# Gated state-space sequence mixer followed by a feed-forward layer, 2048 tokens

A Trainium2 kernel in raw Bass, and a series of changes to it. Each change is traced through the code, then its result is given.

The kernel runs 2048 tokens as eight blocks of 256, each cut into eight chunks of 32 steps, with one instruction stream per engine and hand-counted semaphores. For each block the tensor engine spreads coefficients into PSUM banks 0 to 3, the vector engine builds running products in `pd` and steps a two-component recursion in `Z` and `S`, and the scalar engine squares the projected rows into `sq` and copies them into `raw`. The rows in `raw` are then scaled by reciprocal norms carried as three bf16 parts in `rt3`, and `chunk_operands` turns them into the matmul operands `C`, `E` and `ET`, with the Pool engine doing three of the sums per half. Scores, chunk states, gating, output projection and residual of one block overlap the recursion of the next. Many buffers share bytes (`ET` and `GM` in `raw`, `sq` in `C`, `rt_hi` and `rt_mid` in `VR`), so per-block counts such as `EC`, `RT` and `REC` order much of the reuse.

## The inputs

The reference program's inputs, by name, type and shape:

~~~text
L0_attn_x: float32 [1, 2048, 128]
L0_attn_W_in: float32 [576, 128]
L0_attn_dw_weight: float32 [256, 4]
L0_attn_dw_bias: float32 [256]
L0_attn_W_bc: float32 [4096, 256]
L0_attn_W_out: float32 [128, 256]
L0_attn_skip: float32 [256]
L0_attn_A_log: float32 [32, 32]
L0_attn_dt_bias: float32 [32]
L0_ffn_W1: float32 [512, 128]
L0_ffn_b1: float32 [512]
L0_ffn_W2: float32 [128, 512]
L0_ffn_b2: float32 [128]
L0_ffn_scale: float32 []
~~~

## The kernel

This version passes the check below. Parts that the changes do not touch are left out, as marked.

~~~python
from contextlib import ExitStack
import numpy as np
import concourse.bass as bass
from concourse import mybir
F32 = mybir.dt.float32
BF16 = mybir.dt.bfloat16
ALU = mybir.AluOpType
ACT = mybir.ActivationFunctionType
P = 128
T = 2048
DM = 128
DI = 256
NH = 32
NS = 32
DH = DI // NH
KC = 4
FF = 512
L = 32
TB = 256
NB = T // TB
CH = TB // L
G = NH // 4
GC = G * CH
HG = GC // 2
TT = T // P
NQ = 4
U = G * TB
LN_EPS = 1e-5
NORM_EPS = 1e-8
DT_MIN, DT_MAX, K_MAX = 1e-4, 0.1, 0.5
FG = 4
FT = T // FG
def mixer_kernel(nc, a):
    with ExitStack() as ctx:
        def sb(name, shape, dt=F32):
            return ctx.enter_context(nc.sbuf_tensor(name, shape, dt))
        def sem(name):
            return ctx.enter_context(nc.semaphore(name))
# ... lines 39 to 59 left out
        xt = sb("xt", [P, 2, DM])
        raw = sb("raw", [P, NQ, GC, L])
        x4b = sb("x4b", [3 * NH, TB], BF16)
        rt = sb("rt", [P, TB])
        rt3_all = sb("rt3", [P, NQ, TB], BF16)
        rt3 = rt3_all[0:3 * NH]
        pd = sb("pd", [P, GC, L + 1])
        pi = sb("pi", [P, GC, L + 1])
        bt = sb("bt", [P, GC, L + 1])
        alpha = sb("alpha", [P, GC, L])
        rec_t = sb("rec_t", [P, 2, 2, HG])
        Z = sb("Z", [P, 2, GC, L + 1])
        S = sb("S", [P, 2, GC, L + 1])
        E = sb("E", [P, 2, GC, L])
        C = sb("C", [P, 2, GC, L])
        VR = sb("VR", [P, 2, TB + KC - 1])
        V = sb("V", [P, 2, TB])
        GS = sb("GS", [P, 2, TB])
        YG = sb("YG", [P, 2, TB])
        carry = sb("carry", [P, 2, G, DH])
        ub = sb("ub", [P, GC, L])
        vb = sb("vb", [P, 2, 2, G, 4 * DH])
        VT = YG[:, :, :].rearrange("p a (c l) -> p a c l", l=L)
        psi_end = rt3_all[:, 0:2, :].rearrange("p q t -> p (q t)").bitcast(F32).rearrange(
            "p (i k g c) -> p i k g c", i=2, k=2, g=G)
        rt_hi = VR[:, 0, KC - 1:].bitcast(BF16)[:, 0:TB]
        rt_mid = VR[:, 0, KC - 1:].bitcast(BF16)[:, TB:2 * TB]
        raw_flat = raw[:, :].rearrange("p q a l -> p q (a l)")
        kraw = [raw_flat[:, 1, 512 * gh:512 * gh + 512].rearrange("p (a m) -> p a m", m=4 * DH) for gh in range(2)]
        st_t, st_z, st_s = (raw_flat[:, 1, 1024 + 128 * i:1152 + 128 * i].rearrange(
            "p (k g d) -> p k g d", k=2, g=G) for i in range(3))
        conv = raw_flat[:, 1, 1408:1920].rearrange("p (h t) -> p h t", h=2)
        kin = raw_flat[:, 2, 0:1024].rearrange("p (c k g d) -> p c k g d", c=CH, k=2, g=G)
        hist = raw_flat[:, 3, 0:1024].rearrange("p (c k g d) -> p c k g d", c=CH, k=2, g=G)
        st = [carry] + [hist[:, c] for c in range(1, CH)] + [carry]
        GM = raw[:, 0]
        ET = raw[:, 0:2]
        sq = C[:, 0].rearrange("p a b -> p (a b)").rearrange("p (k c) -> p k c", k=2)
        xT4 = raw[:, 0].rearrange("p a b -> p (a b)")
        xres = raw[:, 2].rearrange("p a b -> p (a b)")
        xsplit = [raw[:, 1].rearrange("p a b -> p (a b)").bitcast(BF16)[:, T * k:T * k + T] for k in range(2)]
        xsplit.append(raw[:, 3].rearrange("p a b -> p (a b)").bitcast(BF16)[:, 0:T])
        xin = E[:, 0].rearrange("p a b -> p (a b)").rearrange("p (i d) -> p i d", d=DM)
        par = C[:, :].rearrange("p a b c -> p (a b c)")[:, 0:TT * 4 * NH].rearrange("p (i k h) -> p i k h", k=4, h=NH)
        tmpf = C[:, :].rearrange("p a b c -> p (a b c)")[:, 2048:4096].rearrange("p (k i h) -> p k i h", k=4, h=NH)
        wv = w_bc[:, :, :].rearrange("p a b -> p (a b)")
        w1 = wv[:, 0:FF]
        w2 = wv[:, FF:2 * FF].rearrange("p (b o) -> p b o", b=4)
        b2b = wv[:, 1024:1152]
        b1 = wv[:, 1152:1156]
        scale = wv[:, 1156:1157]
        lt = wv[:, 1280:1280 + 16 * DM]
# ... lines 112 to 115 left out
        ps = ctx.enter_context(nc.psum_tensor("ps", [P, 8, 512], F32))
        psf = ps[:, :, :].rearrange("p b c -> p (b c)")
        def slot(gh):
            return psf[:, 1024 * gh:1024 * gh + 1024]
        def slot3(gh):
            return slot(gh).rearrange("p (a l) -> p a l", l=L)
# ... lines 122 to 150 left out
        root = sem("root")
        rt_step = sem("rt_step")
        rt3_ready = sem("rt3_ready")
        r_mm = sem("r_mm")
        normed = sem("normed")
        ec = sem("ec")
        ec_pool = sem("ec_pool")
        et_ready = sem("et_ready")
        psi_ready = sem("psi_ready")
# ... lines 160 to 172 left out
        out_mm = sem("out_mm")
        x1_ready = sem("x1_ready")
        ffn_w = sem("ffn_w")
        lt_moved = sem("lt_moved")
        fv = sem("fv")
        fa = sem("fa")
        fp = sem("fp")
        h_mm = sem("h_mm")
        h_ready = sem("h_ready")
        o_mm = sem("o_mm")
        o_step = sem("o_step")
        stored = sem("stored")
        REC = 2 * 2 * L
        EC = 22
        RT = 15
        ORDER = tuple((q, gh) for gh in range(2) for q in range(4))
        PRO_XN = 2 * TT + 2 + 1
        PRO_EXP = 2 * TT + 2 + TT + 3
        PRO_PAR = PRO_EXP + 21
        PRO_SPLIT = PRO_PAR + 4
        PRO_ACT = 1 + 4 + 3 + 4
        FV_XN = 4 + TT
        block = ctx.enter_context(nc.Block())
        loads = [(w_in, a["w_in"]), (coef, a["sel"]), (a_ch, a["A_ch"]), (band, a["band"]), (ident, a["ident"]),
                 (causal, a["causal"]), (conv_w, a["conv_w"]), (conv_b, a["conv_b"]), (skip, a["skip"]),
                 (w_out, a["w_out"])]
        NLOAD = len(loads) + 7
        @block.sync
        def _(sp):
            sp.dma_start(xin, a["x"].rearrange("(i p) d -> p i d", p=P)).then_inc(x_loaded, 16)
            for dst, src in loads:
# ... lines 204 to 222 left out
            def block_rows(b):
                sp.dma_start(x4[:, :], x4_blocks[b]).then_inc(x4_ready, 16)
                sp.dma_start(x4b[:, :], x4b_blocks[b]).then_inc(x4_ready, 16)
                sp.wait_ge(x_loaded, 16)
                sp.wait_ge(x1_ready, b + 1)
                sp.dma_start(xt[:, :, :], xtiles[b]).then_inc(xt_loaded, 16)
            block_rows(0)
            with sp.Fori(1, NB) as b:
                sp.wait_ge(x4_stored, 64)
                sp.wait_ge(rt_step, RT * b)
                block_rows(b)
            sp.wait_ge(w_mm, 8 * NB)
# ... lines 235 to 247 left out
        def _(pe):
            def d_rows(b):
                pe.wait_ge(x4_ready, 32 * b + 32)
                pe.wait_ge(normed, 8 * b)
                for gh in range(2):
                    for g4 in range(4):
                        g = 4 * gh + g4
                        mm = pe.matmul(slot(gh)[:, TB * g4:TB * g4 + TB], coef[:, P * g:P * g + P], x4[:, :],
                                       start=True, stop=True)
                    mm.then_inc(coef_mm, 1)
            def dt_rows(b):
                for gh in range(2):
                    pe.wait_ge(d_out, 2 * b + gh + 1)
                    for g4 in range(4):
                        g = 4 * gh + g4
                        mm = pe.matmul(slot(gh)[:, TB * g4:TB * g4 + TB], sel3[:, P * g:P * g + P], x4b[:, :],
                                       start=True, stop=True)
                    mm.then_inc(coef_mm, 1)
            def value_gate(b, k):
                if k or isinstance(b, int) and b == 0:
                    pe.wait_ge(gm_ready, 8 * b)
                else:
                    pe.wait_ge(vr_ready, b)
                for half in range(2):
                    col = DI * k + P * half
                    mm = pe.matmul(ps[:, 6 + k, TB * half:TB * half + TB], w_in[:, col:col + P],
                                   xnT[:, bass.ts(b, TB)], start=True, stop=True)
                mm.then_inc(val_mm, 1)
            def bc_products(b):
                def sums(k):
                    q, gh = k // 2, k % 2
                    pe.wait_ge(sq_ready, 8 * b + k + 1)
                    for g4 in range(4):
                        g = 4 * gh + g4
                        mm = pe.matmul(ps[32 * q:32 * q + 32, 4, 0:TB], band[:, 28 - 4 * g:60 - 4 * g],
                                       sq[:, k % 2, TB * g4:TB * g4 + TB], start=(g == 0), stop=(g == G - 1))
                    mm.then_inc(nrm_mm, 1)
# ... lines 285 to 300 left out
            def scales(b, between):
                pe.wait_ge(raw_ready, 8 * b + 8)
                for k, (q, gh) in enumerate(ORDER):
                    if k in (0, 2):
                        pe.wait_ge(rt3_ready, 8 * b + 2 * k + 4)
                        pe.wait_ge(rt_step, RT * b + (8 if k == 0 else RT))
                    if k == 6:
                        between()
                    if k >= 2:
                        pe.wait_ge(normed, 8 * b + k - 1)
                    for g4 in range(4):
                        g = 4 * gh + g4
                        mm = pe.matmul(slot(k % 2)[:, TB * g4:TB * g4 + TB], sel3[:, P * g:P * g + P], rt3[:, q, :],
                                       start=True, stop=True)
                    mm.then_inc(r_mm, 1)
            def scores(b, gh, between={}):
                nxt = b + 2 if not isinstance(b, int) or b + 1 < NB else NB
                pe.wait_ge(ec, EC * b + 11 * gh + 11)
                pe.wait_ge(ec_pool, 6 * b + 3 * gh + 3)
                pe.wait_ge(kraw_ready, 2 * b + gh + 1)
                if gh == 0:
                    pe.wait_ge(x1_ready, b + 1)
                    pe.wait_ge(vr_ready, nxt)
                    pe.wait_ge(gate_ready, b + 1)
                else:
                    pe.wait_ge(gm_ready, 8 * b + 4)
                pe.sem_inc(begun, 1)
                for m in range(HG // 4):
                    if m in between:
                        between[m](b + 1)
                    for r in range(4):
                        for comp in range(2):
                            for j in range(4):
                                bank = (j + r) % 4
                                gc = HG * gh + (HG // 4) * bank + m
                                rows = slice(32 * j, 32 * j + 32)
                                mm = pe.matmul(ps[rows, 4 + bank, L * m:L * m + L], E[rows, comp, gc, :],
                                               C[rows, comp, gc, :], start=(comp == 0), stop=(comp == 1))
                mm.then_inc(g_mm, 1)
            def chunk_inputs(b, gh):
# ... lines 341 to 347 left out
                for c in range(CH):
                    for comp in range(2):
                        for g4 in range(4):
                            gc = (4 * gh + g4) * CH + c
                            col = 4 * DH * (2 * c + comp)
                            mm = pe.matmul(ps[32 * g4:32 * g4 + 32, 4, col:col + 4 * DH], ET[:, comp, gc, :],
                                           ub[:, gc, :], start=True, stop=True)
                mm.then_inc(k_mm, 1)
            def outputs(b):
                pe.wait_ge(gm_ready, 8 * b + 8)
                for c in range(CH):
                    pe.wait_ge(vb_ready, 32 * b + 4 * c + 5)
                    for g in range(G):
                        gc = g * CH + c
                        out = ps[32 * (g % 4):32 * (g % 4) + 32, 4, (g // 4) * TB + c * L:(g // 4) * TB + c * L + L]
                        pe.matmul(out, ub[:, gc, :], GM[:, gc, :], start=True, stop=False)
                        pe.matmul(out, vb[:, c % 2, 0, g, :], C[:, 0, gc, :], start=False, stop=False)
                        mm = pe.matmul(out, vb[:, c % 2, 1, g, :], C[:, 1, gc, :], start=False, stop=True)
                    mm.then_inc(y_mm, 1)
            def projection(b):
                pe.wait_ge(yg_step, 3 * b + 3)
                for i in range(2):
                    for half in range(2):
                        mm = pe.matmul(ps[:, 5, DM * i:DM * i + DM], YG[:, half, P * i:P * i + P], w_out[:, half, :],
                                       start=(half == 0), stop=(half == 1))
                mm.then_inc(out_mm, 1)
# ... lines 374 to 387 left out
            def early(b):
                chunk_inputs(b, 0)
                value_gate(b + 1, 0)
# ... lines 391 to 422 left out
            pe.wait_ge(x1_ready, NB + 1)
            def token(t, lo=0, n=DM, step=1):
                return lt[0:1, (t - 1) * DM + lo:(t - 1) * DM + lo + (n - 1) * step + 1:step]
            for r in range(4):
# ... lines 427 to 432 left out
            def hidden(f):
                for hb in range(4):
                    pe.wait_ge(fa, f + 2)
                    pe.wait_ge(fv, FV_XN + 3)
                    k = 4 * f + hb
                    if k >= 2:
                        pe.wait_ge(h_ready, k - 1)
                    pe.matmul(ps[:, 6 + k % 2, :], w1[:, P * hb:P * hb + P], xn2T[:, FT * f:FT * f + FT],
                              start=True, stop=True).then_inc(h_mm, 1)
            def back(f):
                pe.wait_ge(h_ready, 4 * f + 4)
                if f >= 2:
                    pe.wait_ge(o_step, 2 * f - 3)
                for i in range(4):
                    for hb in range(4):
                        mm = pe.matmul(ps[:, 4 + f % 2, DM * i:DM * i + DM], hT[:, f % 2, hb, P * i:P * i + P],
                                       w2[:, hb, :], start=(hb == 0), stop=(hb == 3))
                mm.then_inc(o_mm, 1)
# ... lines 451 to 456 left out
        def _(act):
            def d_copies(b):
                for gh in range(2):
                    act.wait_ge(coef_mm, 4 * b + gh + 1)
                    if gh == 0:
                        act.wait_ge(rec_a, REC * b)
                    act.activation(bt[:, HG * gh:HG * gh + HG, 1:], slot3(gh), ACT.Copy).then_inc(d_out, 1)
            def inverse_products(b):
                act.wait_ge(pd_ready, b + 1)
                act.activation(bt[:, :, 1:], pd[:, :, 1:], ACT.Ln).then_inc(ln_ready, 1)
                act.wait_ge(ln_ready, b + 1)
                act.activation(pi[:, :, 1:], bt[:, :, 1:], ACT.Exp, scale=-1.0).then_inc(pi_ready, 1)
            def values(b, gh, j):
                if gh == 0 and j == 0:
                    act.wait_ge(ub_zero, 1)
                    act.wait_ge(vt_ready, b + 1)
                for g4 in range(4):
                    gc = (4 * gh + g4) * CH
                    act.activation(ub[32 * j:32 * j + 32, gc:gc + CH, DH * j:DH * j + DH],
                                   VT[32 * g4:32 * g4 + 32, gh, :, DH * j:DH * j + DH],
                                   ACT.Copy).then_inc(ub_ready, 1)
            def values_out(b):
                act.wait_ge(val_mm, 2 * b + 1)
                act.wait_ge(tail_ready, b + 1)
                if not isinstance(b, int):
                    act.wait_ge(rt_step, RT * b)
                act.activation(VR[:, :, KC - 1:], ps[:, 6, :].rearrange("p (h t) -> p h t", h=2),
                               ACT.Copy).then_inc(vr_ready, 1)
            def front(b):
                act.wait_ge(conv_step, 8 * b + 8)
                act.wait_ge(yg_step, 3 * b)
                for half in range(2):
                    act.activation(V[:, half, :], conv[:, half, :], ACT.Silu,
                                   bias=conv_b[:, half:half + 1]).then_inc(v_ready, 1)
                act.wait_ge(val_mm, 2 * b + 2)
                act.activation(GS[:, :, :], ps[:, 7, :].rearrange("p (h t) -> p h t", h=2),
                               ACT.Silu).then_inc(gate_ready, 1)
                for k in range(8):
                    q, gh = k // 2, k % 2
                    act.wait_ge(w_mm, 8 * b + k + 1)
                    if k >= 2:
                        act.wait_ge(nrm_mm, 8 * b + k - 1)
                    if k == 2:
                        act.wait_ge(st_ready, 16 * b + 1)
                    act.activation(sq[:, k % 2, :], slot(gh), ACT.Square).then_inc(sq_ready, 1)
                    act.activation(raw[:, q, HG * gh:HG * gh + HG, :], slot3(gh), ACT.Copy).then_inc(raw_ready, 1)
                    values(b, k // 4, k % 4)
                    if k == 4:
                        roots(b, 0)
                    if k == 6:
                        scale_moves(b, 0)
                roots(b, 1)
                scale_moves(b, 1)
            def roots(b, part):
                act.wait_ge(nrm_mm, 8 * b + 4 * part + 4)
                rows = slice(64 * part, 64 * part + 64)
                act.activation(rt[rows, :], ps[rows, 4, 0:TB], ACT.Sqrt).then_inc(root, 1)
            def scale_moves(b, part):
                for k, src in enumerate((rt_hi, rt_mid)):
                    act.wait_ge(rt_step, RT * b + 8 * part + (4, 6)[k] - part)
                    for q in (2 * part, 2 * part + 1):
                        act.activation(rt3[NH * k:NH * k + NH, q, :], src[NH * q:NH * q + NH, :],
                                       ACT.Copy).then_inc(rt3_ready, 1)
            def input_copy(b, gh):
                act.wait_ge(k_mm, 2 * b + gh + 1)
                act.wait_ge(ec, EC * b + 11 * gh + 11)
                act.activation(kraw[gh], ps[:, 4, :].rearrange("p (a m) -> p a m", m=4 * DH),
                               ACT.Copy).then_inc(kraw_ready, 1)
            def input_moves(b, gh):
                act.wait_ge(kraw_ready, 2 * b + gh + 1)
                for j in range(4):
                    for g4 in range(4):
                        act.activation(kin[32 * j:32 * j + 32, :, :, 4 * gh + g4, :].rearrange("p c k d -> p (c k) d"),
                                       kraw[gh][32 * g4:32 * g4 + 32, :, DH * j:DH * j + DH],
                                       ACT.Copy).then_inc(kin_ready, 1)
            def spread_states(b):
                for c in range(CH):
                    act.wait_ge(st_ready, 16 * b + 2 * c + 1)
                    if c >= 2:
                        act.wait_ge(y_mm, 8 * b + c - 1)
                    for j in range(4):
                        rows = slice(32 * j, 32 * j + 32)
                        act.activation(vb[rows, c % 2, :, :, DH * j:DH * j + DH], st[c][rows],
                                       ACT.Copy).then_inc(vb_ready, 1)
# ... lines 541 to 583 left out
        def _(pool):
            def sums(b, gh):
                r = slice(HG * gh, HG * gh + HG)
                pool.wait_ge(ec, EC * b + 11 * gh + 3)
                pool.tensor_tensor(E[:, 1, r], C[:, 0, r], E[:, 1, r], ALU.subtract).then_inc(ec_pool, 1)
                pool.wait_ge(ec, EC * b + 11 * gh + 5)
                pool.tensor_tensor(E[:, 0, r], E[:, 0, r], C[:, 1, r], ALU.subtract).then_inc(ec_pool, 1)
                pool.wait_ge(ec, EC * b + 11 * gh + 9)
                pool.tensor_tensor(C[:, 0, r], C[:, 0, r], pd[:, r, 0:L], ALU.add).then_inc(ec_pool, 1)
            def states(b):
                pool.wait_ge(kin_ready, 32 * b + 32)
                pool.wait_ge(psi_ready, 2 * b + 2)
                for c in range(CH):
                    pool.wait_ge(st_ready, 16 * b + 2 * c + 1)
                    pool.tensor_tensor(st_t[:, :], st[c][:, :], kin[:, c], ALU.add).then_inc(st_step, 1)
                    pool.wait_ge(st_step, 24 * b + 3 * c + 1)
                    for i, dst in enumerate((st_z, st_s)):
# ... lines 601 to 604 left out
                    for i, src in enumerate((st_z, st_s)):
                        pool.wait_ge(st_step, 24 * b + 3 * c + 2 + i)
                        pool.tensor_tensor(st[c + 1][:, i], src[:, 0], src[:, 1], ALU.add).then_inc(st_ready, 1)
            pool.memset(ub[:, :, :], 0.0).then_inc(ub_zero, 1)
            pool.memset(bt[:, :, 0:1], 0.0).then_inc(zeroed, 1)
# ... lines 610 to 620 left out
                sums(0, gh)
            with pool.Fori(1, NB) as b:
                states(b - 1)
                for gh in range(2):
                    sums(b, gh)
            states(NB - 1)
        @block.vector
        def _(dve):
            def input_moves(b):
                dve.wait_ge(kraw_ready, 2 * b + 2)
                for j in range(4):
                    for g4 in range(4):
                        dve.tensor_copy(kin[32 * j:32 * j + 32, :, :, 4 + g4, :].rearrange("p c k d -> p (c k) d"),
                                        kraw[1][32 * g4:32 * g4 + 32, :, DH * j:DH * j + DH]).then_inc(kin_ready, 1)
            def coefficients(b, mask=lambda b: None):
                if not isinstance(b, int):
                    dve.wait_ge(ec_pool, 6 * b)
                dve.wait_ge(d_out, 2 * b + 2)
                dve.tensor_tensor_scan(pd[:, :, :].rearrange("p a l -> p (a l)"), bt[:, :, :].rearrange("p a l -> p (a l)"),
                                       one[:, 0:1].broadcast_to([P, GC * (L + 1)]), 1.0, ALU.mult, ALU.max
                                       ).then_inc(pd_ready, 1)
                dve.wait_ge(pd_ready, b + 1)
                for g in range(G):
                    r = slice(CH * g, CH * g + CH)
                    if g % 4 == 0:
                        dve.wait_ge(coef_mm, 4 * b + 3 + g // 4)
                    dve.scalar_tensor_tensor(out=alpha[:, r], in0=slot3(g // 4)[:, CH * (g % 4):CH * (g % 4) + CH],
                                             scalar=a_ch[:, g:g + 1], in1=pd[:, r, 0:L], op0=ALU.mult,
                                             op1=ALU.mult).then_inc(coef_used, 1)
                mask(b)
                dve.wait_ge(pi_ready, b + 1)
                dve.tensor_tensor(bt[:, :, 1:], pd[:, :, 1:], pi[:, :, 1:], ALU.mult).then_inc(newton, 1)
                dve.wait_ge(newton, 2 * b + 1)
                dve.scalar_tensor_tensor(out=pi[:, :, 1:], in0=bt[:, :, 1:], scalar=2.0, in1=pi[:, :, 1:],
                                         op0=ALU.subtract, op1=ALU.mult, reverse0=True).then_inc(newton, 1)
                dve.wait_ge(newton, 2 * b + 2)
                for gh in range(2):
                    r = slice(HG * gh, HG * gh + HG)
                    dve.tensor_tensor(bt[:, r, 1:], slot3(gh), pi[:, r, 1:], ALU.mult).then_inc(coef_used, 1)
            def recursion(b, between):
                dve.wait_ge(coef_used, 10 * b + 10)
                for k in range(L):
                    if k in between:
                        between[k](b)
                    for i, (coefs, src, dst) in enumerate(((alpha[:, :, k], S[:, :, :, k], Z),
                                                           (bt[:, :, k + 1], Z[:, :, :, k + 1], S))):
                        n = 4 * k + 2 * i
                        for gh in range(2):
                            r = slice(HG * gh, HG * gh + HG)
                            if n:
                                dve.wait_ge(rec_a, REC * b + n - 2 + gh + 1)
                            m = coefs[:, r].unsqueeze(1).broadcast_to([P, 2, HG])
                            dve.tensor_tensor(rec_t[:, gh], m, src[:, :, r], ALU.mult).then_inc(rec_m, 1)
                        for gh in range(2):
                            r = slice(HG * gh, HG * gh + HG)
                            dve.wait_ge(rec_m, REC * b + n + gh + 1)
                            dve.tensor_tensor(dst[:, :, r, k + 1], dst[:, :, r, k], rec_t[:, gh],
                                              ALU.add if i else ALU.subtract).then_inc(rec_a, 1)
            def convolution(b):
                dve.wait_ge(vr_ready, b + 1)
                if not isinstance(b, int):
                    dve.wait_ge(k_mm, 2 * b)
# ... lines 683 to 685 left out
                for k in range(1, KC):
                    for half in range(2):
                        dve.wait_ge(conv_step, 8 * b + 2 * (k - 1) + half + 1)
                        dve.scalar_tensor_tensor(out=conv[:, half, :], in0=VR[:, half, k:k + TB],
                                                 scalar=conv_w[:, half, k:k + 1], in1=conv[:, half, :],
                                                 op0=ALU.mult, op1=ALU.add).then_inc(conv_step, 1)
                dve.wait_ge(conv_step, 8 * b + 8)
                dve.tensor_copy(VR[:, :, 0:KC - 1], VR[:, :, TB:]).then_inc(tail_ready, 1)
            def turn_values(b):
                dve.wait_ge(v_ready, 2 * b + 2)
                dve.transpose(VT[:, :].rearrange("p a b c -> p (a b c)"),
                              V[:, :, :].rearrange("p a b -> p (a b)")).then_inc(vt_ready, 1)
            def row_scales(b, part):
                dve.wait_ge(root, 2 * b + part + 1)
                rows = slice(64 * part, 64 * part + 64)
                n = RT * b + 8 * part
                dve.tensor_scalar(rt[rows, :], rt[rows, :], NORM_EPS, None, ALU.add).then_inc(rt_step, 1)
                dve.wait_ge(rt_step, n + 1)
                dve.reciprocal(rt[rows, :], rt[rows, :]).then_inc(rt_step, 1)
                dve.wait_ge(rt_step, n + 2)
                if part == 0:
                    dve.wait_ge(x4_ready, 32 * b + 32)
                    dve.tensor_tensor(rt[rows, :], rt[rows, :], x4[rows, :], ALU.mult).then_inc(rt_step, 1)
                    dve.wait_ge(rt_step, n + 3)
                    dve.wait_ge(tail_ready, b + 2)
                    dve.wait_ge(st_ready, 16 * b + 1)
                n += 3 - part
                dve.tensor_copy(rt_hi[rows], rt[rows, :]).then_inc(rt_step, 1)
                dve.wait_ge(rt_step, n + 1)
                dve.tensor_tensor(rt[rows, :], rt[rows, :], rt_hi[rows], ALU.subtract).then_inc(rt_step, 1)
                dve.wait_ge(rt_step, n + 2)
                dve.tensor_copy(rt_mid[rows], rt[rows, :]).then_inc(rt_step, 1)
                dve.wait_ge(rt_step, n + 3)
                for q in (2 * part, 2 * part + 1):
                    qr = slice(NH * q, NH * q + NH)
                    dve.tensor_tensor(rt3[2 * NH:3 * NH, q, :], rt[qr, :], rt_mid[qr], ALU.subtract).then_inc(rt_step, 1)
            def normed_slots(b, k0, k1):
                for k in range(k0, k1):
                    q, gh = ORDER[k]
                    r = slice(HG * gh, HG * gh + HG)
                    dve.wait_ge(r_mm, 8 * b + k + 1)
                    dve.tensor_tensor(raw[:, q, r], raw[:, q, r], slot3(k % 2), ALU.mult).then_inc(normed, 1)
            def chunk_operands(b, gh):
                r = slice(HG * gh, HG * gh + HG)
                normed_slots(b, 4 * gh, 4 * gh + 2)
                if gh == 0:
                    row_scales(b, 1)
                n, m = EC * b + 11 * gh, 6 * b + 3 * gh
                def step(out, x, y, op=ALU.mult, after=0):
                    if after:
                        dve.wait_ge(ec, n + after)
                    dve.tensor_tensor(out, x, y, op).then_inc(ec, 1)
                bz, bx, cz, cx = (raw[:, q, r] for q in range(4))
                p, q_, s_r, s_w = Z[:, 0, r, 1:], Z[:, 1, r, 1:], S[:, 0, r], S[:, 1, r]
                if gh == 0:
                    dve.wait_ge(rec_a, REC * b + REC)
                dve.wait_ge(normed, 8 * b + 4 * gh + 2)
                step(bz, bz, pd[:, r, 0:L])
                step(C[:, 0, r], bx, p)
                step(E[:, 1, r], bz, s_r[:, :, 0:L], after=1)
                step(C[:, 1, r], bx, q_)
                step(E[:, 0, r], bz, s_w[:, :, 0:L])
                normed_slots(b, 4 * gh + 2, 4 * gh + 4)
                dve.wait_ge(normed, 8 * b + 4 * gh + 4)
                step(pd[:, r, 0:L], cx, s_r[:, :, 1:], after=1)
                step(cz, cz, pi[:, r, 1:])
                for comp in (1, 0):
                    dve.wait_ge(ec, n + 5)
                    dve.wait_ge(ec_pool, m + 2 - comp)
                    dve.transpose(ET[:, comp, r].rearrange("p a l -> p (a l)"),
                                  E[:, comp, r].rearrange("p a l -> p (a l)")).then_inc(et_ready, 1)
                step(pi[:, r, 0:L], cx, s_w[:, :, 1:], after=7)
                step(C[:, 0, r], cz, p)
                step(C[:, 1, r], cz, q_)
                step(C[:, 1, r], C[:, 1, r], pi[:, r, 0:L], ALU.add, after=10)
                if gh == 1:
                    dve.wait_ge(st_ready, 16 * b + 1)
                    pe2 = psi_end[:, :].rearrange("p i k g c -> p i k (g c)")
                    dve.tensor_tensor(pe2[:, 0], Z[:, :, :, L], pi[:, :, L].unsqueeze(1).broadcast_to([P, 2, GC]),
                                      ALU.mult).then_inc(psi_ready, 1)
                    dve.tensor_copy(pe2[:, 1], S[:, :, :, L]).then_inc(psi_ready, 1)
            def mask_scores(b, gh):
                dve.wait_ge(g_mm, 2 * b + gh + 1)
                for i in range(4):
                    gc = HG * gh + 8 * i
                    dve.tensor_tensor(GM[:, gc:gc + 8, :], ps[:, 4 + i, 0:256].rearrange("p (a l) -> p a l", l=L),
                                      causal[:, :].unsqueeze(1).broadcast_to([P, 8, L]), ALU.mult).then_inc(gm_ready, 1)
            def gated(b):
                dve.wait_ge(y_mm, 8 * b + 8)
                for half in range(2):
                    dve.scalar_tensor_tensor(out=YG[:, half, :], in0=V[:, half, :], scalar=skip[:, half:half + 1],
                                             in1=ps[:, 4, TB * half:TB * half + TB], op0=ALU.mult,
                                             op1=ALU.add).then_inc(yg_step, 1)
                dve.wait_ge(yg_step, 3 * b + 2)
                dve.tensor_tensor(YG[:, :, :], YG[:, :, :], GS[:, :, :], ALU.mult).then_inc(yg_step, 1)
            def residual(b):
                dve.wait_ge(out_mm, b + 1)
                dve.wait_ge(xt_loaded, 16 * b + 16)
                dve.tensor_tensor(xnT[:, bass.ts(b, TB)], ps[:, 5, 0:TB], xt[:, :, :].rearrange("p i d -> p (i d)"),
                                  ALU.add).then_inc(x1_ready, 1)
            count = [0]
            def link(ins):
                count[0] += 1
                ins.then_inc(pro, 1)
                dve.wait_ge(pro, count[0])
# ... lines 791 to 797 left out
            dve.wait_ge(pro, 2 * TT)
            link(dve.tensor_scalar(ln_mv[:, :, 1], ln_mv[:, :, 1], LN_EPS, None, ALU.add))
            dve.wait_ge(pro_act, 1)
            link(dve.reciprocal(ln_rstd[:, :], ln_rstd[:, :]))
# ... lines 802 to 817 left out
            link(dve.tensor_scalar(v, v, 0.11, None, ALU.min))
            link(dve.tensor_scalar(t2, v, 2.0, None, ALU.add))
            link(dve.reciprocal(t2, t2))
            link(dve.tensor_tensor(v, v, t2, ALU.mult))
            link(dve.tensor_tensor(t2, v, v, ALU.mult))
            link(dve.tensor_scalar(t3, t2, 2.0 / 7, 2.0 / 5, ALU.mult, ALU.add))
            link(dve.tensor_tensor(t3, t3, t2, ALU.mult))
            link(dve.tensor_scalar(t3, t3, 2.0 / 3, None, ALU.add))
            link(dve.tensor_tensor(t3, t3, t2, ALU.mult))
            link(dve.tensor_scalar(t3, t3, 2.0, None, ALU.add))
            link(dve.tensor_tensor(t3, t3, v, ALU.mult))
            link(dve.tensor_scalar(dt, t3, DT_MIN, DT_MAX, ALU.max, ALU.min))
            link(dve.tensor_copy(dt_again, dt))
            link(dve.tensor_tensor(dt2, dt, dt, ALU.mult))
            link(dve.tensor_scalar(w, w, 1.0, None, ALU.add))
            link(dve.reciprocal(w, w))
            link(dve.tensor_tensor(w, w, dt, ALU.mult))
            link(dve.tensor_scalar(cc, w, K_MAX, 1.0, ALU.mult, ALU.add))
            dve.wait_ge(pro_act, 1 + 4 + 3)
            link(dve.tensor_copy(sel3[:, :], coef[0:96, :]))
            link(dve.memset(coef[0:64, :], 0.0))
            rows = slice(64, 96)
            link(dve.tensor_tensor(coef[rows, :].rearrange("p (h n) -> p h n", n=NS),
                                   coef[rows, :].rearrange("p (h n) -> p h n", n=NS),
                                   a_exp[rows, :].unsqueeze(1).broadcast_to([32, NH, NS]), ALU.mult))
            assert count[0] == PRO_PAR, (count[0], PRO_PAR)
            dve.wait_ge(pro_act, PRO_ACT)
            link(dve.tensor_copy(xsplit[0][0:NH, :], xT4[0:NH, :]))
            link(dve.tensor_tensor(xres[0:NH, :], xT4[0:NH, :], xsplit[0][0:NH, :], ALU.subtract))
            link(dve.tensor_copy(xsplit[1][0:NH, :], xres[0:NH, :]))
            link(dve.tensor_tensor(xsplit[2][0:NH, :], xres[0:NH, :], xsplit[1][0:NH, :], ALU.subtract))
            dve.wait_ge(zeroed, 7)
            dve.tensor_copy(VR[:, :, 0:KC - 1], VR[:, :, 0:KC - 1]).then_inc(tail_ready, 1)
            dve.sem_inc(x1_ready, 1)
            own = {7: convolution, 25: turn_values, 31: lambda b: row_scales(b, 0)}
            last = {2: lambda b: input_moves(b - 1), 11: lambda b: mask_scores(b - 1, 1), 21: lambda b: gated(b - 1),
                    24: lambda b: residual(b - 1)}
            coefficients(0)
            recursion(0, own)
            for gh in range(2):
                chunk_operands(0, gh)
            with dve.Fori(1, NB) as b:
                coefficients(b, lambda b: mask_scores(b - 1, 0))
                recursion(b, {**own, **last})
                for gh in range(2):
                    chunk_operands(b, gh)
            mask_scores(NB - 1, 0)
            input_moves(NB - 1)
            mask_scores(NB - 1, 1)
            gated(NB - 1)
            residual(NB - 1)
            dve.wait_ge(x1_ready, NB + 1)
            for i in range(TT):
                ins = dve.bn_stats(ln_stats[:, i, :], x1[:, i, :])
                ins.then_inc(pro, 1)
            for i in range(TT):
                dve.wait_ge(pro, PRO_SPLIT + i + 1)
                dve.bn_aggr(ln_mv[:, i, :], ln_stats[:, i, :]).then_inc(pro, 1)
            dve.wait_ge(pro, PRO_SPLIT + 2 * TT)
            dve.tensor_scalar(ln_mv[:, :, 1], ln_mv[:, :, 1], LN_EPS, None, ALU.add).then_inc(fv, 2)
            dve.wait_ge(fa, 1)
            dve.reciprocal(ln_rstd[:, :], ln_rstd[:, :]).then_inc(fv, 2)
# ... lines 880 to 885 left out
            dve.scalar_tensor_tensor(out=w1, in0=ps[:, 4, :], scalar=scale, in1=w1, op0=ALU.mult,
                                     op1=ALU.add).then_inc(fv, 1)
            dve.scalar_tensor_tensor(out=w2, in0=ps[:, 5, :].rearrange("p (b o) -> p b o", b=4), scalar=scale,
                                     in1=w2, op0=ALU.mult, op1=ALU.add).then_inc(fv, 1)
            dve.tensor_tensor(x1, x1, b2b.unsqueeze(1).broadcast_to([P, TT, DM]), ALU.add).then_inc(fv, 1)
            dve.wait_ge(fv, FV_XN + 3)
            for f in range(FG):
                dve.wait_ge(o_mm, f + 1)
                dve.tensor_tensor(yout[:, 4 * f:4 * f + 4, :], ps[:, 4 + f % 2, :].rearrange("p (i d) -> p i d", d=DM),
                                  x1[:, 4 * f:4 * f + 4, :], ALU.add).then_inc(o_step, 2)
_SHAPES = {"x": (T, DM), "w_in": (DM, 2 * DI + 2 * NH), "w_bc": (2, P, NQ * NH * NS), "w_out": (P, 2, DM),
           "conv_w": (P, 2, KC), "conv_b": (P, 2), "skip": (P, 2), "dt_bias": (NH,), "A_log": (NH, NS), "A_ch": (P, G),
           "w1": (DM, FF), "w2": (P, 4, DM), "b1": (P, 4), "b2": (DM,), "scale": (1,),
           "sel": (P, NH * NS), "band": (P, 60), "ident": (P, P), "causal": (P, L)}
def kernel(**inputs):
# ... lines 901 to 907 left out
    def halves(v):
        return v.reshape((2, P) + v.shape[1:]).swapaxes(0, 1)
# ... lines 910 to 926 left out
    for name, shape in _SHAPES.items():
# ... lines 928 to 930 left out
        args[name] = nc.dram_tensor(f"in_{name}", shape, F32, kind="ExternalInput").ap()
    args["x4"] = nc.dram_tensor("x4_scratch", (P, T), F32, kind="Internal").ap()
    args["x4b"] = nc.dram_tensor("x4b_scratch", (3 * NH, T), BF16, kind="Internal").ap()
    args["y"] = nc.dram_tensor("out_y", (T, DM), F32, kind="ExternalOutput").ap()
# ... lines 935 to 938 left out
~~~

## The check

Each version is built for the chip and then run in the instruction-level simulator with its race detector on. The run must end, and the outputs must be finite and agree with the reference within bounds. A version can fail by a data race (a PSUM bank conflict among them), a semaphore race, a deadlock, NaN or inf, wrong values, a read of memory that it has not written, or a refusal by the build. The simulator fills memory that was never written with NaN and refuses most reads of bytes that still belong to an earlier tile.

## Change 1, to the kernel above

~~~diff
--- before.py
+++ after.py
@@ -745,19 +745,17 @@
                 step(E[:, 1, r], bz, s_r[:, :, 0:L], after=1)
                 step(C[:, 1, r], bx, q_)
                 step(E[:, 0, r], bz, s_w[:, :, 0:L])
-                normed_slots(b, 4 * gh + 2, 4 * gh + 4)
-                dve.wait_ge(normed, 8 * b + 4 * gh + 4)
-                step(pd[:, r, 0:L], cx, s_r[:, :, 1:], after=1)
-                step(cz, cz, pi[:, r, 1:])
+                step(raw[:, 0, r], cx, s_r[:, :, 1:], after=6)
+                step(raw[:, 1, r], cx, s_w[:, :, 1:])
+                dve.wait_ge(ec_pool, m + 1)
+                step(C[:, 0, r], cz, p, after=2)
+                dve.wait_ge(ec_pool, m + 2)
+                step(C[:, 1, r], cz, q_)
                 for comp in (1, 0):
-                    dve.wait_ge(ec, n + 5)
-                    dve.wait_ge(ec_pool, m + 2 - comp)
+                    dve.wait_ge(ec, n + 10)
                     dve.transpose(ET[:, comp, r].rearrange("p a l -> p (a l)"),
                                   E[:, comp, r].rearrange("p a l -> p (a l)")).then_inc(et_ready, 1)
-                step(pi[:, r, 0:L], cx, s_w[:, :, 1:], after=7)
-                step(C[:, 0, r], cz, p)
-                step(C[:, 1, r], cz, q_)
-                step(C[:, 1, r], C[:, 1, r], pi[:, r, 0:L], ALU.add, after=10)
+                step(C[:, 1, r], C[:, 1, r], raw[:, 1, r], ALU.add, after=10)
                 if gh == 1:
                     dve.wait_ge(st_ready, 16 * b + 1)
                     pe2 = psi_end[:, :].rearrange("p i k g c -> p i k (g c)")
@@ -849,16 +847,20 @@
             dve.wait_ge(zeroed, 7)
             dve.tensor_copy(VR[:, :, 0:KC - 1], VR[:, :, 0:KC - 1]).then_inc(tail_ready, 1)
             dve.sem_inc(x1_ready, 1)
-            own = {7: convolution, 25: turn_values, 31: lambda b: row_scales(b, 0)}
-            last = {2: lambda b: input_moves(b - 1), 11: lambda b: mask_scores(b - 1, 1), 21: lambda b: gated(b - 1),
-                    24: lambda b: residual(b - 1)}
+            own = {17: convolution, 25: turn_values, 31: lambda b: row_scales(b, 0)}
+            last = {2: lambda b: input_moves(b - 1), 9: lambda b: mask_scores(b - 1, 1), 20: lambda b: gated(b - 1),
+                    23: lambda b: residual(b - 1)}
             coefficients(0)
             recursion(0, own)
+            row_scales(0, 1)
+            normed_slots(0, 0, 4)
             for gh in range(2):
                 chunk_operands(0, gh)
             with dve.Fori(1, NB) as b:
                 coefficients(b, lambda b: mask_scores(b - 1, 0))
                 recursion(b, {**own, **last})
+                row_scales(b, 1)
+                normed_slots(b, 0, 4)
                 for gh in range(2):
                     chunk_operands(b, gh)
             mask_scores(NB - 1, 0)
~~~

The change adds calls of `row_scales(b, 1)` and `normed_slots(b, 0, 4)` ahead of `chunk_operands`, reorders that function's steps with two products going to `raw`, and shifts four callbacks within `recursion`. Two things are to be checked: whether every `ec` count awaited in `chunk_operands` is supplied by steps issued before the wait, and whether `row_scales(b, 1)` and each normalised slot run exactly once per block.

In `chunk_operands(0, 0)` n is 0. Five `step` calls precede `step(raw[:, 0, r], cx, s_r[:, :, 1:], after=6)`, so they supply an `ec` of 5, and that call waits for 6 before issuing the sixth step itself. The transposes likewise await `n + 10` after nine steps. These counts are not supplied, but both waits stand behind the head of the function.

That head is unedited: it still holds `normed_slots(b, 4 * gh, 4 * gh + 2)` and, for `gh == 0`, `row_scales(b, 1)`. With the calls added after `recursion(0, own)` and the function's second `normed_slots` call removed, slots 0 and 1 are scaled twice, slots 6 and 7 never, and `row_scales(0, 1)` runs twice.

Part 0 adds 8 to `rt_step` and the first part 1 adds 7, giving 15. In the repeat, `dve.wait_ge(rt_step, n + 1)` asks for 9 and passes on old increments. The reciprocal reads `rt[rows, :]` unordered with the repeated addition that writes it. The Trainium skill ("VectorE: DVE Perf Modes") says the DRAIN does not make a same-engine read-after-write safe. This race on `rt` is met before the `ec` wait.

Verdict: it fails with a data race.

Result: the version failed with a data race.

~~~text
RaceCondition: Single-core race (core 0)
READ(rt) without proper synchronization with prior op WRITE(rt) which is DVE instruction #380, but this READ is only synchronized with DVE instructions through #375.
Prior Instruction I-5189 : DVE TensorScalarPtr wait:S[root]>=2 out=[dt.float32@rt_set+16384:[[256, 64], [1, 256]]] in=[dt.float32@rt_set+16384:[[256, 64], [1, 256]], 0.00000001] op0=AluOpType.add reverse0=False op1=AluOpType.bypass reverse1=False apply_transpose=False is_tensor_scalar_addr=False is_scalar_tensor_tensor=False is_tensor_tensor_scan=False negate_second_output=False  update:S[rt_step]++1
Current Instruction I-5191 : DVE Reciprocal wait:S[rt_step]>=9 out=[dt.float32@rt_set+16384:[[256, 64], [1, 256]]] in=[dt.float32@rt_set+16384:[[256, 64], [1, 256]]]  update:S[rt_step]++1
~~~

## Change 2, to the kernel above

This one passes the check and is taken as given; a later change starts from it.

~~~diff
--- before.py
+++ after.py
@@ -478,8 +478,6 @@
             def values_out(b):
                 act.wait_ge(val_mm, 2 * b + 1)
                 act.wait_ge(tail_ready, b + 1)
-                if not isinstance(b, int):
-                    act.wait_ge(rt_step, RT * b)
                 act.activation(VR[:, :, KC - 1:], ps[:, 6, :].rearrange("p (h t) -> p h t", h=2),
                                ACT.Copy).then_inc(vr_ready, 1)
             def front(b):
~~~

## Change 3, on top of change 2

~~~diff
--- before.py
+++ after.py
@@ -478,6 +478,8 @@
             def values_out(b):
                 act.wait_ge(val_mm, 2 * b + 1)
                 act.wait_ge(tail_ready, b + 1)
+                if not isinstance(b, int):
+                    act.wait_ge(rt_step, RT * b)
                 act.activation(VR[:, :, KC - 1:], ps[:, 6, :].rearrange("p (h t) -> p h t", h=2),
                                ACT.Copy).then_inc(vr_ready, 1)
             def front(b):
@@ -631,8 +633,6 @@
                         dve.tensor_copy(kin[32 * j:32 * j + 32, :, :, 4 + g4, :].rearrange("p c k d -> p (c k) d"),
                                         kraw[1][32 * g4:32 * g4 + 32, :, DH * j:DH * j + DH]).then_inc(kin_ready, 1)
             def coefficients(b, mask=lambda b: None):
-                if not isinstance(b, int):
-                    dve.wait_ge(ec_pool, 6 * b)
                 dve.wait_ge(d_out, 2 * b + 2)
                 dve.tensor_tensor_scan(pd[:, :, :].rearrange("p a l -> p (a l)"), bt[:, :, :].rearrange("p a l -> p (a l)"),
                                        one[:, 0:1].broadcast_to([P, GC * (L + 1)]), 1.0, ALU.mult, ALU.max
~~~

The change restores the `rt_step` wait in `values_out` and removes from `coefficients` the `ec_pool` wait ahead of the scan that writes `pd`. Two things are to be checked: whether `d_out` at `2 * b + 2` implies that `sums(b - 1, 1)` has finished reading `pd`, and whether block `b`'s writes to `C[:, 0]` stay ordered after the Pool engine's last addition there.

The third operation of `sums(b - 1, 1)` reads `pd[:, r, 0:L]` once step 9 of that half is counted in `ec`, and raises `ec_pool` to 6b. `d_out` comes from `d_copies(b)`, which waits for `coef_mm` and `rec_a`; `d_rows(b)` waits for `x4_ready` and for `normed` at 8b, reached before step 6. None of these counts a Pool operation. The vector queue's own transposes ask for `m + 2 - comp`, at most 6(b - 1) + 3 + 2 = 6b - 1. `scores(b - 1, 1)` does ask for 6b, but it also needs `gm_ready` from `mask_scores(b - 1, 0)`, which stands behind the scan on the vector queue. Five Pool operations are therefore ordered and the sixth is not.

For `C[:, 0]`, the first writer in block b is the Square into `sq`, after `act.wait_ge(val_mm, 2 * b + 2)`. `value_gate(b, 1)` waits for `gm_ready` at 8b, hence for `mask_scores(b - 1, 1)`, for `scores(b - 1, 1)` and for `ec_pool` at 6b. That order holds. The scan overwrites all of `pd` with the Pool engine's last read still open: a data race.

Verdict: it fails with a data race.

Result: the version failed with a data race.

~~~text
RaceCondition: Single-core race (core 0)
WRITE(pd) without proper synchronization with prior op READ(pd) which is Pool instruction #21, but this WRITE is only synchronized with Pool instructions through #20.
Prior Instruction I-4193 :  PL TensorTensor wait:S[ec]>=20 out=[dt.float32@C_set+1024:[[4096, 128], [1, 1024]]] in=[dt.float32@C_set+1024:[[4096, 128], [1, 1024]], dt.float32@pd_set+1056:[[2112, 128], [33, 32], [1, 32]]] op=AluOpType.add  update:S[ec_pool]++1
[cut]
~~~

## Change 4, to the kernel above

~~~diff
--- before.py
+++ after.py
@@ -93,7 +93,7 @@
         hist = raw_flat[:, 3, 0:1024].rearrange("p (c k g d) -> p c k g d", c=CH, k=2, g=G)
         st = [carry] + [hist[:, c] for c in range(1, CH)] + [carry]
         GM = raw[:, 0]
-        ET = raw[:, 0:2]
+        ET = raw[:, 2:4]
         sq = C[:, 0].rearrange("p a b -> p (a b)").rearrange("p (k c) -> p k c", k=2)
         xT4 = raw[:, 0].rearrange("p a b -> p (a b)")
         xres = raw[:, 2].rearrange("p a b -> p (a b)")
@@ -185,7 +185,7 @@
         REC = 2 * 2 * L
         EC = 22
         RT = 15
-        ORDER = tuple((q, gh) for gh in range(2) for q in range(4))
+        ORDER = ((0, 0), (1, 0), (0, 1), (1, 1), (2, 0), (3, 0), (2, 1), (3, 1))
         PRO_XN = 2 * TT + 2 + 1
         PRO_EXP = 2 * TT + 2 + TT + 3
         PRO_PAR = PRO_EXP + 21
~~~

The change places `ET` in `raw[:, 2:4]` instead of `raw[:, 0:2]` and reorders `ORDER` so that both halves of rows 0 and 1 precede rows 2 and 3. Two things are to be checked: whether `chunk_operands` has made its last reads of `cz` and `cx` before the transposes write `ET`, and whether every `raw` slot that `chunk_operands(b, 0)` reads has already been normalised.

`cz` is `raw[:, 2, r]` and `cx` is `raw[:, 3, r]`, so the new `ET[:, 0, r]` and `ET[:, 1, r]` occupy the same bytes. `for comp in (1, 0)` writes `ET[:, 1, r]` first, after `dve.wait_ge(ec, n + 5)` and `ec_pool` at m + 1. The five counted steps are those into `bz`, `C` and `E`. `step(pd[:, r, 0:L], cx, s_r[:, :, 1:], after=1)` is the sixth, and no wait before the transpose asks for 6. The write over `raw[:, 3, r]` is thus unordered with that read: a data race on `raw`. A chip would be harmed as well, since steps 8 to 10 read `cx` and `cz` after the transposes have replaced them.

`ORDER[0:4]` is now (0, 0), (1, 0), (0, 1), (1, 1). `chunk_operands(b, 0)` calls `normed_slots` for positions 0 to 3, which are rows 0 and 1 only. (2, 0) and (3, 0) are positions 4 and 5, normalised in `chunk_operands(b, 1)`. The first half therefore reads `cz` and `cx` unscaled. That fault is one of values, visible only in the outputs, so the race is met first.

Verdict: it fails with a data race.

Result: the version failed with a data race.

~~~text
RaceCondition: Single-core race (core 0)
WRITE(raw) without proper synchronization with prior op READ(raw) which is DVE instruction #383, but this WRITE is only synchronized with DVE instructions through #382.
Prior Instruction I-5194 : DVE TensorTensor wait:S[ec]>=1 out=[dt.float32@pd_set:[[2112, 128], [33, 32], [1, 32]]] in=[dt.float32@raw_set+6144:[[8192, 128], [1, 1024]], dt.float32@S_set+1:[[4224, 128], [33, 32], [1, 32]]] op=AluOpType.mult  update:S[ec]++1
Current Instruction I-5198 : DVE StreamTranspose wait:S[ec_pool]>=1 out=[dt.float32@raw_set+6144:[[8192, 128], [1, 1024]]] in=[dt.float32@E_set+2048:[[4096, 128], [1, 1024]]]  update:S[et_ready]++1
~~~

## Change 5, to the kernel above

~~~diff
--- before.py
+++ after.py
@@ -727,9 +727,7 @@
                     dve.tensor_tensor(raw[:, q, r], raw[:, q, r], slot3(k % 2), ALU.mult).then_inc(normed, 1)
             def chunk_operands(b, gh):
                 r = slice(HG * gh, HG * gh + HG)
-                normed_slots(b, 4 * gh, 4 * gh + 2)
-                if gh == 0:
-                    row_scales(b, 1)
+                normed_slots(b, 4 + 2 * gh, 6 + 2 * gh)
                 n, m = EC * b + 11 * gh, 6 * b + 3 * gh
                 def step(out, x, y, op=ALU.mult, after=0):
                     if after:
@@ -739,8 +737,9 @@
                 p, q_, s_r, s_w = Z[:, 0, r, 1:], Z[:, 1, r, 1:], S[:, 0, r], S[:, 1, r]
                 if gh == 0:
                     dve.wait_ge(rec_a, REC * b + REC)
-                dve.wait_ge(normed, 8 * b + 4 * gh + 2)
+                dve.wait_ge(normed, 8 * b + 2 * gh + 6)
                 step(bz, bz, pd[:, r, 0:L])
+                step(cz, cz, pi[:, r, 1:])
                 step(C[:, 0, r], bx, p)
                 step(E[:, 1, r], bz, s_r[:, :, 0:L], after=1)
                 step(C[:, 1, r], bx, q_)
~~~

The change gives the first `normed_slots` call in `chunk_operands` a different slot range, drops the `row_scales(b, 1)` call there, and adds an early multiplication of `cz` by `pi`. Two things are to be checked: whether `cz` takes the `pi` factor once, with the `ec` counts matching `EC`, and whether `rt_step` and `normed` still reach every count that `scales` awaits.

The added `step(cz, cz, pi[:, r, 1:])` precedes the identical call that the diff leaves in place after the second `normed_slots`. `cz` therefore takes the factor twice, and each half issues 12 steps, 24 per block against `EC = 22`. All of these stand behind the opening `normed_slots` call of `chunk_operands`.

In block 0, `row_scales(0, 0)` leaves `rt_step` at 8, and its moves leave `rt3_ready` at 4. `scales` issues k = 0 and 1 on those counts, so `r_mm` is 2. At k = 2 it waits for `rt3_ready` at 8. The missing four come from `scale_moves(0, 1)`, which waits for `rt_step` at 8 + 4 - 1 = 11. The vector queue, which raises `rt_step`, no longer runs `row_scales(0, 1)` and opens `chunk_operands(0, 0)` with `normed_slots(0, 4, 6)`, waiting for `r_mm` at 5.

Vector waits on tensor, tensor on scalar, scalar on vector: a deadlock. A second circle lies behind it: k = 2 also needs `normed` at 1, while the vector queue demands slot 4 before it normalises any slot. The `rt3_ready` wait is written ahead of that one, so it is met first.

Verdict: it deadlocks.

Result: the version deadlocked.

~~~text
DeadlockException: Deadlock detected!
simulate(): machine quiescent with 17 timeline(s) still parked — deadlock:
  core 0 I-365: parked on SemWait { wait: SyncWait { sync_type: semaphore, id: 131, ant_name: Some("rt3_ready"), wait_mode: sem_ge_imm, wait_value: Some(8), wait_reg: None }, receive_overhead_ns: 12 }
  core 0 I-3778: parked on SemWait { wait: SyncWait { sync_type: semaphore, id: 130, ant_name: Some("rt_step"), wait_mode: sem_ge_imm, wait_value: Some(11), wait_reg: None }, receive_overhead_ns: 8 }
  core 0 I-3779: parked on DeviceAcquire { device: Engine { engine: Activation, component: WAIT_STAGE }, role: OTHER, parts: DeviceParts { mask: 65535, mode: 0 } }
  core 0 I-3781: parked on DeviceAcquire { device: Engine { engine: Activation, component: WAIT_STAGE }, role: OTHER, parts: DeviceParts { mask: 65535, mode: 0 } }
[cut]
~~~
